# A change to a kernel

A Trainium2 kernel in raw Bass. Each change is traced through the code before it is run; then its result is given, and at the end why.

## The inputs

From the reference program:

~~~python
kernel_name = 'mk_adj_resnorm_d4_adj_64_10cda7'
~~~

The reference program's inputs, by name, type and shape:

~~~text
x: float32 [4096, 64]
adj: float32 [4096, 4096]
L0_gnn_weight: float32 [4, 64, 64]
L1_gnn_W_gat: float32 [64, 64]
L1_gnn_a_gat: float32 [128, 1]
L1_gnn_w_ih_e: float32 [192, 128]
L1_gnn_w_hh_e: float32 [192, 64]
L1_gnn_b_ih_e: float32 [192]
L1_gnn_b_hh_e: float32 [192]
L1_gnn_w_ih_n: float32 [192, 64]
L1_gnn_w_hh_n: float32 [192, 64]
L1_gnn_b_ih_n: float32 [192]
L1_gnn_b_hh_n: float32 [192]
L2_gnn_weight: float32 [64, 64]
L2_gnn_bias: float32 [64]
L3_gnn_weight: float32 [64, 64]
L3_gnn_bias: float32 [64]
~~~

## The kernel

This version passes the check below. Parts that the changes do not touch are left out, as marked.

~~~python
from contextlib import ExitStack
import numpy as np
import concourse.bass as bass
from concourse import mybir
ALU = mybir.AluOpType
ACT = mybir.ActivationFunctionType
AX_X = mybir.AxisListType.X
F32 = mybir.dt.float32
BF16 = mybir.dt.bfloat16
I16 = mybir.dt.int16
U8 = mybir.dt.uint8
P = 128
N = 4096
F = 64
NB = N // P
QC = 1024
NQ = N // QC
GB = 4
NS = NB // GB
HALF = 512
CB = QC // P
RING = 4
SLOTS = NQ * NS
# ... lines 24 to 29 left out
CODE_SCALE = 2.0 ** 27
# ... lines 31 to 38 left out
def adjacency_stack(nc, adjT, x, xT, cheb_w, gatWT, gat_a2, wieT, wheT, bie, bhe, winT, whnT, bin_, bhn,
                    w2, b2, w3, b3, out):
    adj_slots = adjT.rearrange("(g k p) (q c) -> p g k q c", k=GB, p=P, c=QC)
    codes_dram = nc.dram_tensor("codes", [SLOTS, 2, P, GB * HALF], U8, kind="Internal").ap()
    ctx = ExitStack()
    with ctx:
# ... lines 45 to 48 left out
        ps = ctx.enter_context(nc.psum_tensor("ps", [P, 8, HALF], F32))
        WORK = 26 * 1024
        ring = sb("ring", [P, RING, GB, QC])
# ... lines 52 to 55 left out
        turn_in = sb("turn_in", [P, QC])
# ... lines 57 to 60 left out
        work = sb("work", [P, WORK])
# ... lines 62 to 75 left out
        w_hid = sb("w_hid", [F + 1, 2, 4 * F])
# ... lines 77 to 87 left out
        def carve(words, reset=None):
            if reset is not None:
                at[0] = reset
            a = at[0]
            at[0] += words
            assert at[0] <= WORK, at[0]
            return work[:, a:a + words]
# ... lines 95 to 99 left out
        sets = [carve(2 * GB * QC // 2) for _ in range(2)]
        signs = sets[1].bitcast(BF16).rearrange("p (t k c) -> p t k c", t=2, k=GB)
        linked_in = sets[0][:, GB * HALF:2 * GB * HALF].bitcast(BF16).rearrange("p (q h c) -> p q h c", q=NQ, h=2)
        mask, later = (w[:, 0:GB * HALF].bitcast(BF16).rearrange("p (t k c) -> p t k c", t=2, k=GB) for w in sets)
        xT_parts = [w[0:F, GB * HALF:2 * GB * HALF] for w in sets]
        codes = carve(2 * GB * HALF // 4).bitcast(U8).rearrange("p (t k c) -> p t k c", t=2, k=GB)
        row_sum = carve(NQ * QC).rearrange("p (q c) -> p q c", c=QC)
        count_in = carve(QC)
        spare = work[:, WORK - 2 * GB * QC:WORK].rearrange("p (r k c) -> p r k c", r=2, k=GB)
        assert at[0] <= WORK - 2 * GB * QC
        more_words = carve(2 * 2 * QC // 2, 0)
        less_words = carve(2 * 2 * QC // 2)
        negs_words = carve(2 * 2 * QC)
        more, less = (w.bitcast(BF16).rearrange("p (t k c) -> p t k c", t=2, k=2) for w in (more_words, less_words))
        negs = negs_words.rearrange("p (t k c) -> p t k c", t=2, k=2)
        parts2 = carve(NB * 3 * F // 2).bitcast(BF16).rearrange("p (b n) -> p b n", n=3 * F)
        hid = carve(CB * 8 * F).rearrange("p (c g n) -> p c g n", c=CB, g=2)
        parts = carve(NB * 3 * F // 2).bitcast(BF16).rearrange("p (b n) -> p b n", n=3 * F)
        weighted_in = carve(QC)
        hT = carve(QC)[0:F + 1, :]
        h2T = carve(HALF)
        own = carve(GB * P).rearrange("p (k c) -> p k c", k=GB)
        shares = carve(CB * P).rearrange("p (c n f) -> p c n f", c=CB, n=2)
# ... lines 123 to 130 stand in the diff
        U_COLS = 128
        KD = F + 5
        ROWS = 96
        fold_hi = carve(4 * HALF, 0).rearrange("p (i c) -> p i c", c=HALF)
        aggT = carve(N // 2)
        angles = carve(3 * QC).rearrange("p (u c) -> p u c", u=3)
        fold_odd = carve(8 * HALF).rearrange("p (i c) -> p i c", c=HALF)
        assert at[0] == 11 * QC
# ... lines 139 to 145 left out
        logs = [stage_words[:], carve(QC), turn_in[:]]
        kc, kx = stats[:, 4, :], stats[:, 6, :]
        fold_lo = Y[:].rearrange("p b f -> p (b f)").rearrange("p (i c) -> p i c", c=HALF)
# ... lines 149 to 151 left out
        sums2_in = [turn_in[:]] * 3 + [x_moved_words[:, 0:QC]]
        points = ring[:, 1, 2:4, :].rearrange("p k c -> p (k c)").rearrange("p (b f) -> p b f", f=F)
        rooms = [fold_odd[:, 4 * i:4 * i + 4, :].rearrange("p i c -> p (i c)").rearrange("p (b f) -> p b f", f=F)
                 for i in range(2)]
        def strip(quad):
            return ring[:, 2 + quad % 2].rearrange("p k (t c) -> p (k t) c", c=HALF)
        def strip_part(quad, t):
            return ring[:, 2 + quad % 2].rearrange("p k (i t c) -> p t (k i) c", i=2, t=2)[:, t]
        def own_blocks(slot, s):
            first = slot[:, 0, s * GB * P:(s * GB + 1) * P]
            return bass.AP(first.tensor, first.offset, [first.ap[0], (QC + P, GB), (1, P)])
# ... lines 163 to 175 left out
        units, off_units, own_units = [], [], []
        for five in range(UNITS // 5):
            for kind in "OODOD" if five < UNITS // 5 - 1 else "OOODD":
                left, stream = (off_left, off_units) if kind == "O" else (own_left, own_units)
# ... lines 180 to 183 left out
        for stream in (off_units, own_units):
# ... lines 185 to 188 left out
        for stream in (off_units, own_units):
# ... lines 190 to 194 left out
        for u in units:
            u.sums = 4 if u.off else 5
            u.edges = ring[:, 0, u.place % 4, :] if u.off else ring[:, 1, u.place % 2, :]
        for u in off_units:
# ... lines 199 to 201 left out
        quad_ends = [u.n for u in off_units if u.place % GB == GB - 1]
# ... lines 203 to 228 left out
        L2_TILES += [(Q, s) for Q in (2, 3) for s in range(NS)]
        def ends_at(Q):
            return L2_TILES.index((Q, NS - 1))
        SUM_AT, READ_AT, SPREAD_AT = (15, 17, 25), (17, 19, 27), (18, 20, 28)
        TURN_AT, OUT_AT = (22, 23, 30), (24, 25)
# ... lines 234 to 240 stand in the diff
        loaded = [sem(f"loaded{r}") for r in range(RING)]
        consts_in = sem("consts_in")
        x_in = sem("x_in")
        tile_in = [sem(f"tile_in{r}") for r in range(RING0)]
        xT_in = [sem(f"xT_in{i}") for i in range(2)]
# ... lines 246 to 281 left out
        pair_used = sem("pair_used")
# ... lines 283 to 305 left out
        code_loaded = [sem(f"code_loaded{r}") for r in range(4)]
        decay_used = sem("decay_used")
        decay_dve = sem("decay_dve")
        decay_act = sem("decay_act")
        decay_pool = sem("decay_pool")
# ... lines 311 to 354 left out
        size_act = sem("size_act")
        size_ready = sem("size_ready")
        far_squared = sem("far_squared")
        centred = sem("centred")
        spread_summed = sem("spread_summed")
# ... lines 360 to 366 stand in the diff
            def __init__(self, t):
                self.t = t
                self.p, rest = divmod(t, SLOTS)
                self.turn, self.s = t // NS, t % NS
                q = rest // NS
# ... lines 372 to 378 left out
                self.ranked = self.t if self.p == 0 else self.t - SLOTS if self.p == 2 else None
                self.half = self.p // 2
                self.rows = ((0,), (1, 2), (3,))[self.p]
        tiles = [Tile(t) for t in range(3 * SLOTS)]
# ... lines 383 to 385 left out
        for a in tiles:
            want = (a.q, a.g)
            if a.t % SLOTS == 0:
# ... lines 389 to 401 left out
            a.room = ring[:, a.slot] if a.slot < RING else spare[:, a.slot - RING]
        slot_after = last_use[0:RING]
        def waits_for_tile(eng, a):
            eng.wait_ge(tile_in[a.slot], a.arrived)
        def loads(q, s):
            return (q * 2 + s // RING + 1) * 16
# ... lines 408 to 410 left out
        def _(sp):
            def wait_for_last_use(t):
                sp.wait_ge(tile_multiplied, t + 1)
                sp.wait_ge(tile_masked, t + 1)
                if t >= SLOTS:
                    sp.wait_ge(tile_signed, min(t + 1 - SLOTS, SLOTS))
            for a in tiles:
# ... lines 418 to 421 left out
                sp.dma_start(a.room, adj_slots[:, a.g:a.g + 1, :, a.q:a.q + 1, :].rearrange(
                    "p a k b c -> p (a k) (b c)")).then_inc(tile_in[a.slot], 16)
                if a.t == 2:
                    for i in range(2):
                        sp.dma_start(xT_parts[i], xT[:, i * (N // 2):(i + 1) * (N // 2)]).then_inc(xT_in[i], 16)
            for q in range(NQ):
                for s in range(NS):
                    r, g = s % RING, source_group(q, s)
                    if q == 0 and s < RING:
                        wait_for_last_use(slot_after[s])
                    else:
                        sp.wait_ge(pair_used, q * PAIRS + (2 + 2 * (s - RING + 1)))
                    sp.dma_start(ring[:, r], adj_slots[:, g:g + 1, :, q:q + 1, :].rearrange(
# ... lines 435 to 448 stand in the diff
                r = u.place // 2 % 2
                b = u.J * CB + u.k
                src = adj_slots[:, b // GB:b // GB + 1, b % GB:b % GB + 2, u.I:u.I + 1, :].rearrange(
                    "p a k b c -> p (a k) (b c)")
                sp.dma_start(ring[:, 0, 2 * r:2 * r + 2], src).then_inc(edges_in[0][r], 16)
            def load_own(u):
                src = adj_slots[:, u.rows // GB:u.rows // GB + 1, u.rows % GB, u.I:u.I + 1, :].rearrange(
                    "p a b c -> p (a b c)")
                sp.dma_start(u.edges, src).then_inc(edges_in[1][u.place % 2], 16)
            def load_strip(quad):
                J, I = units[quad_ends[quad]].J, units[quad_ends[quad]].I
                for t in range(2):
                    first = t * HALF + quad % 2 * 2 * P
# ... lines 462 to 475 stand in the diff
            for done, kind, i in sorted(turns):
                if kind == 0:
                    sp.wait_ge(gathered, done)
                    load_own(own_units[i])
                if kind == 1:
                    sp.wait_ge(gathered, done)
                    load_off(off_units[i])
                if kind == 2:
                    sp.wait_ge(mirror_weighted, 2 * GB * (i - 1))
                    load_strip(i)
        @block.gpsimd
        def _(pool):
            steps = [0]
            def step(ins):
                steps[0] += 1
                ins.then_inc(pool_steps, 1)
                pool.wait_ge(pool_steps, steps[0])
# ... lines 493 to 515 left out
            step(nc.gpsimd.memset(code_bias[:], MAX_NEIGH - CODE_BIAS))
            step(nc.gpsimd.memset(later_or_self[:], -1.0))
            step(nc.gpsimd.affine_select(out=later_or_self[:], in_=later_or_self[:], compare_op=ALU.is_gt, fill=0.0,
                                         base=0, pattern=[[-1, P]], channel_multiplier=1))
            diagonal(later_or_self[:], 0, CODE_BIAS, P)
# ... lines 521 to 529 stand in the diff
                pool.wait_ge(ut_copied, 4 + h)
                nc.gpsimd.tensor_scalar(signs_w[:, cols], UT[F:F + 3, cols], -FAR / DIST_SCALE, None,
                                        ALU.mult).then_inc(last_signs_copied, 1)
                pool.wait_ge(vt_tail_copied, 4 + h)
                pool.wait_ge(last_signs_copied, 2 * h + 1)
# ... lines 535 to 547 left out
        def _(pe):
# ... lines 549 to 577 left out
            def count(a):
                u = a.t % 2
                pe.wait_ge(tile_signed, a.t - SLOTS + 1)
                if a.s == 0:
                    if a.turn == NQ:
                        pe.wait_ge(codes_made, 2 * SLOTS)
                    else:
                        pe.wait_ge(counts_copied, a.turn - NQ)
                for h in range(2):
                    for k in range(GB):
                        mm = nc.tensor.matmul(ps[k * 32:(k + 1) * 32, 6 + h, :], ones[:],
                                              signs[:, u, k, h * HALF:(h + 1) * HALF], start=a.s == 0,
# ... lines 590 to 610 left out
            for a in tiles:
# ... lines 612 to 621 left out
                for pair in range(2):
                    for h in range(2):
                        start, stop = a.s == 0 and pair == 0, a.s == NS - 1 and pair == 1
                        cols = slice(h * HALF, (h + 1) * HALF)
# ... lines 626 to 632 left out
                if a.t == 2 * SLOTS:
# ... lines 634 to 644 left out
            pe.wait_ge(row_added, 4 * SLOTS)
            pe.wait_ge(codes_made, 4 * SLOTS)
# ... lines 647 to 655 left out
            pe.sem_inc(pair_used, 2)
# ... lines 657 to 682 left out
            def hidden(n, blocks):
                pe.wait_ge(sums_weighted, n + 1)
                pe.wait_ge(scores_read, n + 1)
                for c in blocks:
# ... lines 687 to 689 left out
                    nc.tensor.matmul(ps[:, bank, :], hT[:, cols], w_hid[:].rearrange("p g n -> p (g n)"),
# ... lines 691 to 709 left out
            for q in range(NQ):
                for m in range(PAIRS):
                    s, pair = divmod(m, 2)
                    g, r = source_group(q, s), s % RING
# ... lines 714 to 730 left out
                    for i in range(2):
# ... lines 732 to 735 left out
                        for h in range(2):
                            cols = slice(h * HALF, (h + 1) * HALF)
                            if start and q:
                                pe.wait_ge(sums_copied[h], 2 * q - 1)
                            nc.tensor.matmul(ps[0:F, h, :], rows, ring[:, r, k, cols], start=start, stop=stop)
# ... lines 741 to 749 left out
                    mm.then_inc(pair_used, 1)
            def decayed(i):
                Q, s = L2_TILES[i]
                pe.wait_ge(part_made[1][2], s // 2 + 1)
                pe.wait_ge(decay_act, i + 1)
                pe.wait_ge(decay_pool, i + 1)
                if dve_decays(i + 1):
                    pe.wait_ge(decay_dve, dve_decays(i + 1))
                if s == 0 and Q < 2:
                    for copied in sums_copied:
                        pe.wait_ge(copied, 2 * NQ)
                if s == 0 and Q == 2:
                    pe.wait_ge(hid_read, NB)
# ... lines 763 to 775 stand in the diff
                mm.then_inc(decay_used, 1)
            def fold_sums(Q):
                pe.wait_ge(sum2_copied, 2 * (Q + 1))
                for c in range(CB):
                    mm = nc.tensor.matmul(ps[:, FOLD_BANKS[Q], c * F:(c + 1) * F], sums2_in[Q][:, c * P:(c + 1) * P],
# ... lines 781 to 793 left out
            def turn_last_nodes(h):
                if h == 0:
                    pe.wait_ge(ext_ready, NQ)
                    pe.wait_ge(moved_kept, NQ - 1)
                else:
                    wait_for_copies(4)
                for c in range(GB):
                    mm = nc.tensor.transpose(ps[:, 7, c * P:(c + 1) * P], U[:, 3 * CB + h * GB + c, :], ident[:])
# ... lines 802 to 818 stand in the diff
                if u.n >= 2:
                    pe.wait_ge(sum_made, u.n - 1)
                for h in range(2):
                    cols = slice(u.I * QC + h * HALF, u.I * QC + (h + 1) * HALF)
                    mm = nc.tensor.matmul(ps[:, u.banks + h, :], UT[:, u.rows * P:(u.rows + 1) * P], VT[:, cols],
                                          start=True, stop=True)
                mm.then_inc(dist_ready, 1)
            def push_apart(u):
# ... lines 827 to 831 left out
                for h in range(2):
                    cols = slice(u.I * QC + h * HALF, u.I * QC + (h + 1) * HALF)
# ... lines 834 to 859 left out
            def gather(u):
# ... lines 861 to 867 left out
                for h in range(2):
                    mm = nc.tensor.matmul(ps[h * F:(h + 1) * F, u.sums, :], points[:, u.rows, :],
                                          u.edges[:, h * HALF:(h + 1) * HALF], start=u.first, stop=u.last)
# ... lines 871 to 886 left out
            for i in range(12, SLOTS - 1):
                decayed(i)
# ... lines 889 to 892 left out
                if i == SLOTS - 3:
                    distances(units[0])
            for n in range(LAST_PERIOD):
# ... lines 896 to 911 left out
                if n == 0:
                    decayed(SLOTS - 1)
# ... lines 914 to 918 left out
            for n in range(NQ):
                for j in range(GB):
                    for h in range(2):
                        cols = slice(n * HALF + j * P, n * HALF + (j + 1) * P)
# ... lines 923 to 925 left out
        def copy_product(act, n):
# ... lines 927 to 930 left out
            nc.scalar.activation(turn_in[:, HALF:QC], ps[:, last.banks + 1, :], ACT.Copy).then_inc(product_copied, 1)
        def split_act(act):
            for t in range(NQ + 2):
                for m in range(3):
                    n = t - m
                    if 0 <= n < NQ:
# ... lines 937 to 942 left out
                        nc.scalar.activation(parts[:, blocks, m * F:(m + 1) * F], rest, ACT.Copy).then_inc(
# ... lines 944 to 948 left out
        def _(act):
# ... lines 950 to 960 left out
            for g, (wT, b_in, b_hid) in enumerate(((wheT, bie, bhe), (whnT, bin_, bhn))):
                put(w_hid[0:F, g, 0:2 * F], wT[:, 0:2 * F])
                put(w_hid[0:F, g, 3 * F:4 * F], wT[:, 2 * F:3 * F])
                put(bias_tmp[F:F + 1, 2 * g, :], b_in)
                put(bias_tmp[F:F + 1, 2 * g + 1, :], b_hid)
# ... lines 966 to 970 left out
            def make_codes(a):
# ... lines 972 to 974 left out
                for i, (bank, k) in enumerate(((6, 2), (2, 0))):
                    act.wait_ge(rank_ready, 2 * a.ranked + i + 1)
                    nc.scalar.activation(codes[:, u, k:k + 2, :].rearrange("p k c -> p (k c)"),
                                         ps[:, bank:bank + 2, :].rearrange("p k c -> p (k c)"), ACT.Relu,
                                         bias=code_bias[:], scale=1.0).then_inc(codes_made, 1)
# ... lines 980 to 982 left out
            def make_signs(a):
                u = a.t % 2
                waits_for_tile(act, a)
                if a.t - SLOTS >= 2:
                    act.wait_ge(counts_made, a.t - SLOTS - 1)
                else:
                    act.wait_ge(first_read, 5)
                    act.wait_ge(rank_ready, 2 * SLOTS)
# ... lines 991 to 993 left out
            def copy_counts(n):
# ... lines 995 to 997 left out
                nc.scalar.activation(count_in, ps[:, 6:8, :].rearrange("p h c -> p (h c)"), ACT.Copy).then_inc(
# ... lines 999 to 1009 left out
            for u in range(2):
                act.wait_ge(codes_stored[u], SLOTS * 16)
# ... lines 1012 to 1014 left out
            act.preload_act_table_set("exp_and_others")
            def copy_sums(n):
                act.wait_ge(pair_used, (n + 1) * PAIRS + 2)
                if n:
                    act.wait_ge(hid_ready, n * CB)
                nc.scalar.activation(weighted_in[:, HALF:QC], ps[:, 1, :], ACT.Copy).then_inc(sums_copied[1], 1)
                nc.scalar.activation(turn_in[:, HALF:QC], ps[:, 3, :], ACT.Copy).then_inc(sums_copied[1], 1)
            def copy_h(n):
# ... lines 1023 to 1025 left out
                nc.scalar.activation(hT[0:F, :], ps[0:F, 6:8, :].rearrange("p h c -> p (h c)"), ACT.Copy).then_inc(
                    hT_copied, 1)
            def exps(n):
                act.wait_ge(gate_steps, n * GATE_STEPS + 11)
                nc.scalar.activation(small[:, 4], small[:, 2], ACT.Exp).then_inc(exps_made, 1)
                nc.scalar.activation(small[:, 5, :, 0], small[:, 3, :, 1], ACT.Exp).then_inc(exps_made, 1)
            def read_hidden(n, blocks):
                if n:
                    act.wait_ge(layer1_sum, n)
                for c in blocks:
                    act.wait_ge(hid_ready, n * CB + c + 1)
                    halves = ps[:, 5 + c % 3, :].rearrange("p (g n) -> p g n", g=2)
                    nc.scalar.activation(hid[:, c, :, 0:2 * F], halves[:, :, 0:2 * F], ACT.Tanh, scale=0.5)
                    nc.scalar.activation(hid[:, c, :, 2 * F:4 * F], halves[:, :, 2 * F:4 * F], ACT.Copy).then_inc(
                        hid_read, 1)
            def new_state(n):
                act.wait_ge(new_raw, n + 1)
                nc.scalar.activation(gate[:], gate[:], ACT.Tanh).then_inc(new_made, 1)
# ... lines 1044 to 1047 left out
            def copy_rows(n):
# ... lines 1049 to 1051 left out
                nc.scalar.activation(h2T, ps[:, 4, :], ACT.Copy).then_inc(h2T_copied, 1)
            def read_supports(n):
# ... lines 1054 to 1056 left out
                nc.scalar.activation(support[:].rearrange("p c f -> p (c f)"), ps[:, 4, :], ACT.Copy,
                                     scale=CODE_SCALE).then_inc(support_read, 1)
            def part2(n, m):
                blocks = slice(n * CB, (n + 1) * CB)
                if m:
                    act.wait_ge(rest_made[1][m - 1], n + 1)
                else:
# ... lines 1064 to 1069 stand in the diff
                    act.wait_ge(loaded[s % RING], loads(q, s))
                    if s < 2:
                        act.wait_ge(diag_cut, q * 2 + s + 1)
                    act.wait_ge(pair_used, q * PAIRS + m + 1)
                    nc.scalar.activation(negs[:, pair], ring[:, s % RING, 2 * pair:2 * pair + 2, :], ACT.Relu,
                                         scale=-1.0).then_inc(negs_made, 1)
# ... lines 1076 to 1087 left out
                    if q >= 2 and m == 11:
                        read_supports(q - 2)
                        part2(q - 2, 0)
                    if q and m == 11:
                        read_hidden(q - 1, range(4, CB))
                    if q >= 2 and m == 13:
                        part2(q - 2, 1)
                    if q and m == 15:
# ... lines 1096 to 1109 stand in the diff
                    act.wait_ge(sum2_turned, Q)
                else:
                    act.wait_ge(hid_ready, NB)
                nc.scalar.activation(sums2_in[Q][:, HALF:QC], ps[:, 2 * Q + 1, :], ACT.Copy).then_inc(sum2_copied, 1)
            def root2(g):
# ... lines 1115 to 1119 left out
                nc.scalar.activation(stats[:, 5, blocks], stats[:, 4, blocks], ACT.Exp, scale=-0.5).then_inc(
                    root2_made, 1)
            def copy_nodes(n):
                act.wait_ge(vt_copied, n + 1)
                cols = slice(n * QC, (n + 1) * QC)
                banks = ps[:, 2 * n:2 * n + 2, :].rearrange("p h c -> p (h c)")
                nc.scalar.activation(UT[:, cols], banks[0:ROWS], ACT.Copy, scale=-2.0 * DIST_SCALE).then_inc(
                    ut_copied, 1)
                nc.scalar.activation(VT[F:ROWS, cols], banks[MOVE:U_COLS], ACT.Copy).then_inc(vt_tail_copied, 1)
                nc.scalar.activation(signs_w[:, cols], banks[F:F + 3], ACT.Copy, scale=2.0 * FAR).then_inc(
                    signs_copied, 1)
# ... lines 1131 to 1163 stand in the diff
                    copy_sums2(SUM_AT.index(i))
                if i in ROOT_AT:
                    root2(ROOT_AT.index(i))
                if i - 1 in OUT_AT:
                    copy_nodes(OUT_AT.index(i - 1))
            def copy_last_nodes(h):
                act.wait_ge(vt_copied, 4 + h)
                cols = slice(3 * QC + h * HALF, 3 * QC + (h + 1) * HALF)
                nc.scalar.activation(UT[:, cols], ps[0:ROWS, 7, :], ACT.Copy, scale=-2.0 * DIST_SCALE).then_inc(
                    ut_copied, 1)
                nc.scalar.activation(VT[F:ROWS, cols], ps[MOVE:U_COLS, 7, :], ACT.Copy).then_inc(vt_tail_copied, 1)
            def raise_dist(u):
# ... lines 1176 to 1178 left out
                nc.scalar.activation(u.log, ps[:, u.banks:u.banks + 2, :].rearrange("p h c -> p (h c)"),
                                     ACT.Relu, bias=DIST_SCALE, scale=1.0).then_inc(raised, 1)
            raise_dist(units[0])
            for n in range(LAST_PERIOD):
                v = unit_at(n - 1)
                if v:
                    act.wait_ge(sum_made, v.n + 1)
                    nc.scalar.activation(v.angle, v.angle, ACT.Ln, bias=1.0, scale=2.0 / DIST_SCALE).then_inc(
                        angle_made, 1)
                u = unit_at(n)
                if u:
                    act.wait_ge(prod_made, u.n + 1)
                    nc.scalar.activation(u.log, u.log, ACT.Ln, bias=TINY_PROD, scale=1.0).then_inc(log_made, 1)
# ... lines 1192 to 1197 left out
                    nc.scalar.activation(u.angle, u.log, ACT.Exp, scale=0.5).then_inc(root_made, 1)
                if unit_at(n + 1):
                    raise_dist(units[n + 1])
                if u:
                    nc.scalar.activation(u.log, u.log, ACT.Exp, scale=-0.5).then_inc(inv_made, 1)
# ... lines 1203 to 1210 left out
            def scale_sums(n):
                act.wait_ge(sums_read, n + 1)
                act.wait_ge(scales_made, 1)
                for c in range(CB):
                    b = n * CB + c
                    ins = nc.scalar.activation(Y[:, b, :], ps[:, 2 * n + c // GB, c % GB * P + F:(c % GB + 1) * P],
                                               ACT.Copy, scale=kc[:, b:b + 1])
# ... lines 1218 to 1223 left out
            def size_roots(i):
# ... lines 1225 to 1228 left out
                nc.scalar.activation(stats[:, 2, two], stats[:, 3, two], ACT.Exp, scale=-0.5).then_inc(size_act, 1)
            def size_decay(i):
                two = slice(2 * i * CB, 2 * (i + 1) * CB)
                act.wait_ge(size_ready, i + 1)
                nc.scalar.activation(stats[:, 3, two], stats[:, 1, two], ACT.Exp, scale=-2.0).then_inc(size_act, 1)
# ... lines 1234 to 1237 left out
            def scale_rows(n):
                act.wait_ge(spread_summed, n + 1)
                blocks = slice(n * CB, (n + 1) * CB)
                nc.scalar.activation(stats[:, 7, blocks], stats[:, 7, blocks], ACT.Ln, bias=EPS,
                                     scale=1.0 / F).then_inc(root_act, 1)
                act.wait_ge(root_act, 2 * n + 1)
                nc.scalar.activation(stats[:, 8, blocks], stats[:, 7, blocks], ACT.Exp, scale=-0.5).then_inc(
                    root_act, 1)
                act.wait_ge(root_act, 2 * n + 2)
                for b in range(n * CB, (n + 1) * CB):
                    ins = nc.scalar.activation(X[:, b, :], Y[:, b, :], ACT.Copy, scale=stats[:, 8, b:b + 1])
# ... lines 1249 to 1270 left out
        def _(dve):
# ... lines 1272 to 1274 left out
                def step(ins):
                    n[0] += 1
                    ins.then_inc(s, 1)
                    dve.wait_ge(s, base + n[0])
# ... lines 1279 to 1281 left out
                def step(ins):
                    count[0] += 1
                    ins.then_inc(norm0_steps, 1)
                    dve.wait_ge(norm0_steps, (n - 1) * NORM_SUMS + count[0])
# ... lines 1286 to 1308 left out
            def make_weights():
# ... lines 1310 to 1315 left out
                V.tensor_scalar(turn_w[:, 1, F:P], cheb_sb[:, 2, :], 2.0, None, ALU.mult)
                V.tensor_scalar(turn_w[:, 2, F:P], cheb_sb[:, 3, :], 2.0, None, ALU.mult)
                for g in range(2):
                    V.memset(w_hid[0:F, g, 2 * F:3 * F], 0.0)
# ... lines 1320 to 1326 stand in the diff
                dve.drain().then_inc(weights_made, 1)
            def read_first(n):
                dve.wait_ge(first_ready, n + 1)
                V.tensor_tensor(Y[:, n * 8:(n + 1) * 8, :], ps[:, 4 + n % 2, :].rearrange("p (c f) -> p c f", f=F),
                                X[:, n * 8:(n + 1) * 8, :], ALU.add).then_inc(first_read, 1)
# ... lines 1332 to 1340 left out
            def copy_product_dve(n):
# ... lines 1342 to 1345 left out
                V.tensor_copy(turn_in[:, 0:HALF], ps[:, last.banks, :]).then_inc(product_copied, 1)
# ... lines 1347 to 1379 left out
            def make_masks(a):
# ... lines 1381 to 1383 left out
                if n == SLOTS:
                    dve.wait_ge(counts_made, SLOTS)
                first = a.half * HALF
                V.tensor_scalar(mask[:, u], a.room[:, :, first:first + HALF], 0.0, None, ALU.not_equal).then_inc(
# ... lines 1388 to 1449 left out
            def gate_step(n, first):
                count = [first]
                def step(ins):
                    count[0] += 1
                    ins.then_inc(gate_steps, 1)
                    dve.wait_ge(gate_steps, n * GATE_STEPS + count[0])
                return step
            def row_step(l, n, first):
                count = [first]
                def step(ins):
                    count[0] += 1
                    ins.then_inc(row_steps[l], 1)
                    dve.wait_ge(row_steps[l], n * (7 - l) + count[0])
                return step
            def copy_sums(n):
                dve.wait_ge(pair_used, (n + 1) * PAIRS + 2)
                if n:
                    dve.wait_ge(hid_ready, n * CB)
                V.tensor_copy(weighted_in[:, 0:HALF], ps[:, 0, :]).then_inc(sums_copied[0], 1)
                V.tensor_copy(turn_in[:, 0:HALF], ps[:, 2, :]).then_inc(sums_copied[0], 1)
# ... lines 1470 to 1476 stand in the diff
                dve.wait_ge(diag_steps, 4 * (n + 1))
                if n == 0:
                    dve.wait_ge(rows_read, 1)
                V.tensor_scalar(own_link[:, :, 0], diag[:, blocks], 0.0, None, ALU.is_gt).then_inc(degree_steps, 1)
                V.tensor_scalar(own_link[:, :, 1], diag[:, blocks], 0.0, None, ALU.is_lt).then_inc(degree_steps, 1)
# ... lines 1482 to 1484 left out
            def score_gate(n):
                step = gate_step(n, 0)
                blocks = slice(n * CB, (n + 1) * CB)
                dve.wait_ge(degree_steps, 3 * (n + 1))
                dve.wait_ge(scores_ready, n + 1)
                V.tensor_copy(scores, ps[:, 5, 0:2 * CB].rearrange("p (c n) -> p c n", n=2)).then_inc(scores_read, 1)
                dve.wait_ge(scores_read, n + 1)
                step(V.tensor_copy(num, degrees[:, blocks, :]))
                step(V.tensor_scalar(linked, num, 0.0, None, ALU.is_gt))
                step(V.scalar_tensor_tensor(e, scores, LEAK, scores, ALU.mult, ALU.max))
                step(V.tensor_tensor(e, e, linked, ALU.mult))
                step(V.tensor_scalar(linked, linked, NEG_INF, -NEG_INF, ALU.mult, ALU.add))
                step(V.tensor_tensor(e, e, linked, ALU.add))
                step(V.tensor_reduce(top[:, :, 0], e, AX_X, ALU.max))
                step(V.tensor_scalar(top[:, :, 0], top[:, :, 0], -NEG_INF, None, ALU.max))
                step(V.tensor_tensor(e, e, top[:, :, 0:1].broadcast_to([P, CB, 2]), ALU.subtract))
                step(V.tensor_scalar(top[:, :, 1], top[:, :, 0], -1.0, -NEG_INF, ALU.mult, ALU.add))
                step(V.tensor_reduce(z[:, :, 0], num, AX_X, ALU.add))
            def share_gate(n):
                step = gate_step(n, 11)
                step(V.tensor_scalar(z[:, :, 0], z[:, :, 0], -1.0, float(N), ALU.mult, ALU.add))
                dve.wait_ge(exps_made, 2 * (n + 1))
                step(V.tensor_tensor(z[:, :, 0], z[:, :, 0], ex0[:, :, 0], ALU.mult))
                step(V.tensor_tensor(wt, ex, num, ALU.mult))
                step(V.tensor_reduce(z[:, :, 1], wt, AX_X, ALU.add))
                step(V.tensor_tensor(z[:, :, 0], z[:, :, 0], z[:, :, 1], ALU.add))
                step(V.reciprocal(z[:, :, 1], z[:, :, 0]))
                step(V.tensor_tensor(wt, ex, z[:, :, 1:2].broadcast_to([P, CB, 2]), ALU.mult))
                V.tensor_copy(shares.rearrange("p c n f -> p (c n) f"), wt.rearrange("p c n -> p (c n)").unsqueeze(
                    2).broadcast_to([P, 2 * CB, F])).then_inc(shares_made, 1)
            def weigh_sums(n):
                dve.wait_ge(shares_spread, n + 1)
                V.tensor_tensor(weighted_in, weighted_in, ps[:, 6:8, :].rearrange("p h c -> p (h c)"),
                                ALU.mult).then_inc(sums_weighted, 1)
# ... lines 1519 to 1540 stand in the diff
                V.tensor_tensor(Y[:, blocks, :], gate[:, :, 0, :], X[:, blocks, :], ALU.add).then_inc(layer1_sum, 1)
            def centre_rows(l, n):
                step = row_step(l, n, 0)
                blocks = slice(n * CB, (n + 1) * CB)
                dve.wait_ge(layer1_sum if l == 1 else bias_added, n + 1)
# ... lines 1546 to 1563 left out
            def rest2(n, m):
                blocks = slice(n * CB, (n + 1) * CB)
                dve.wait_ge(part_made[1][m], n + 1)
                if m:
                    dve.wait_ge(rest_made[1][0], n + 1)
                V.tensor_tensor(support[:], support[:], parts2[:, blocks, m * F:(m + 1) * F], ALU.subtract).then_inc(
                    rest_made[1][m], 1)
            for q in range(NQ):
                for m in range(PAIRS):
                    s, pair = divmod(m, 2)
                    r = s % RING
                    dve.wait_ge(loaded[r], loads(q, s))
                    if s < 2 and pair == 0:
                        mine = own_blocks(ring[:, r], s)
# ... lines 1578 to 1587 left out
                    edges = ring[:, r, 2 * pair:2 * pair + 2, :]
                    dve.wait_ge(pair_used, q * PAIRS + m + 1)
# ... lines 1590 to 1599 left out
                    if q and m == 3:
                        score_gate(q - 1)
                    if q >= 2 and m == 4:
                        centre_rows(1, q - 2)
                    if q and m == 5:
                        share_gate(q - 1)
# ... lines 1606 to 1609 left out
                    if q and m == 8:
                        weigh_sums(q - 1)
                    if m == 9:
                        cut_own_edges(q)
                    if q >= 2 and m == 12:
                        rest2(q - 2, 0)
                    if q and m == 13:
                        reset_gate(q - 1)
                    if q and m == 14:
                        raw_gate(q - 1)
                    if q >= 2 and m == 14:
                        rest2(q - 2, 1)
                    if q and m == 15:
# ... lines 1623 to 1630 stand in the diff
                if Q:
                    dve.wait_ge(sum2_turned, Q)
                else:
                    dve.wait_ge(hid_ready, NB)
                V.tensor_copy(sums2_in[Q][:, 0:HALF], ps[:, 2 * Q, :]).then_inc(sum2_copied, 1)
            def scale2(g):
                count = [g * SCALE2_STEPS]
                def step(ins):
                    count[0] += 1
                    ins.then_inc(scale2_steps, 1)
                    dve.wait_ge(scale2_steps, count[0])
# ... lines 1642 to 1669 left out
            def copy_nodes(n):
                dve.wait_ge(uv_ready, n + 1)
                V.tensor_copy(VT[0:F, n * QC:(n + 1) * QC],
                              ps[0:F, 2 * n:2 * n + 2, :].rearrange("p h c -> p (h c)")).then_inc(vt_copied, 1)
            def copy_last_nodes(h):
                dve.wait_ge(uv_ready, 4 + h)
                V.tensor_copy(VT[0:F, 3 * QC + h * HALF:3 * QC + (h + 1) * HALF], ps[0:F, 7, :]).then_inc(vt_copied, 1)
            def read_sums2(Q):
                dve.wait_ge(sum2_turned, Q + 1)
                blocks = slice(Q * CB, (Q + 1) * CB)
                V.tensor_tensor(Y[:, blocks, :], ps[:, FOLD_BANKS[Q], :].rearrange("p (c f) -> p c f", f=F), Y[:, blocks, :],
                                ALU.add).then_inc(sum2_read, 1)
                dve.wait_ge(sum2_read, Q + 1)
                V.tensor_tensor(Y[:, blocks, :], Y[:, blocks, :], b2_sb[:].unsqueeze(1).broadcast_to(wide),
                                ALU.add).then_inc(bias_added, 1)
# ... lines 1685 to 1697 stand in the diff
            rest2(2, 1)
            update_gate(3)
            join_gate(3)
            end_gate(3)
            centre_rows(1, 3)
# ... lines 1703 to 1713 stand in the diff
                    copy_sums2(SUM_AT.index(i))
                if i in READ_AT:
                    read_sums2(READ_AT.index(i))
                if i in SPREAD_AT:
                    row_spread(2, SPREAD_AT.index(i))
# ... lines 1719 to 1742 left out
            def add_direct(u):
                dve.wait_ge(gathered, u.n + 1)
                wait_for_sums()
                sums = aggT[:, u.I * HALF:(u.I + 1) * HALF]
                V.tensor_tensor(sums, sums, ps[:, u.sums, :], ALU.add).then_inc(direct_added, 1)
                sums_added[0] += 1
            def add_mirror(quad, u):
                dve.wait_ge(mirrored, quad + 1)
                wait_for_sums()
                first = u.J * HALF + quad % 2 * 2 * P
# ... lines 1753 to 1776 left out
            for n in range(LAST_PERIOD):
# ... lines 1778 to 1805 left out
                if n == 3:
                    dve.wait_ge(decay_used, SLOTS)
# ... lines 1808 to 1907 left out
        def _(sp):
            for n in range(NQ):
                blocks = slice(n * CB, (n + 1) * CB)
                sp.wait_ge(rows_out, n + 1)
                sp.dma_start(out[:, blocks, :], X[:, blocks, :]).then_inc(out_stored, 16)
            sp.wait_ge(out_stored, NQ * 16)
# ... lines 1914 to 1942 left out
~~~

## The check

Each version is built for the chip and then run in the instruction-level simulator with its race detector on. The run must end, and the outputs must be finite and agree with the reference within bounds. A version can fail by a data race, a semaphore race, a deadlock, NaN or inf, wrong values, a read of memory that it has not written, or a refusal by the build. The simulator fills memory that was never written with NaN and refuses most reads of bytes that still belong to an earlier tile.

## Change 1, to the kernel above

~~~diff
--- before.py
+++ after.py
@@ -123,8 +123,10 @@
         small = carve(16 * 2 * CB).rearrange("p (i c n) -> p i c n", i=16, c=CB)
         gate_words = carve(CB * 2 * F)
         gate = gate_words.rearrange("p (c g f) -> p c g f", c=CB, g=2)
-        code_in = negs_words.bitcast(U8).rearrange("p (r h k c) -> p r h k c", r=4, h=2, k=GB)
-        decay = [w.bitcast(I16).rearrange("p (k c) -> p k c", k=GB) for w in (more_words, less_words)]
+        code_in = ring[:, 0].rearrange("p k c -> p (k c)").bitcast(U8).rearrange("p (r h k c) -> p r h k c", r=4, h=2, k=GB)
+        decay_rooms = [work[:, WORK - 2 * QC:WORK], ring[:, 1, 0:2, :].rearrange("p k c -> p (k c)"), more_words, less_words]
+        decay = [w.bitcast(I16).rearrange("p (k c) -> p k c", k=GB) for w in decay_rooms]
+        DECAYS = len(decay)
         support = room_f
         square_rooms = [None, gate_words[:, 0:CB * F].rearrange("p (c f) -> p c f", f=F), room_f[:]]
         MOVE = 96
@@ -234,7 +236,14 @@
         FOLD_BANKS = (0, 2, 4, 7)
         GROUPS = ((0, 1), (2,), (3,))
         ROOT_AT, SCALE_AT = (21, 29), (22, 30)
-        ACT_ONLY = 8
+        ACT_ONLY = 12
+        def wait_for_room(eng, i):
+            if i == 1:
+                eng.wait_ge(pair_used, 2 + 2 * (SLOTS - RING + 2))
+            if i in (2, 3):
+                eng.wait_ge(pair_used, 2 + 2 * SLOTS)
+            if i >= DECAYS:
+                eng.wait_ge(decay_used, i - DECAYS + 1)
         def dve_decays(i):
             return max(i - ACT_ONLY, 0)
         block = ctx.enter_context(nc.Block())
@@ -360,7 +369,7 @@
         root_act = sem("root_act")
         rows_out = sem("rows_out")
         N_PUTS = 20
-        GATE_STEPS = 25
+        GATE_STEPS = 24
         SCALE2_STEPS = 18
         NORM_SUMS = 5
         class Tile:
@@ -435,14 +444,16 @@
                         "p a k b c -> p (a k) (b c)")).then_inc(loaded[r], 16)
             for u in range(2):
                 sp.wait_ge(codes_stored[u], SLOTS * 16)
-            sp.wait_ge(pair_used, 2 + 2 * SLOTS)
+            def wait_for_codes_read(n):
+                sp.wait_ge(decay_act, n)
+                sp.wait_ge(decay_pool, n)
+                if dve_decays(n):
+                    sp.wait_ge(decay_dve, dve_decays(n))
+            sp.wait_ge(pair_used, 2 + 2 * (SLOTS - RING + 1))
             for i, (Q, s) in enumerate(L2_TILES):
                 r = i % RING
                 if i >= RING:
-                    sp.wait_ge(decay_act, i - RING + 1)
-                    sp.wait_ge(decay_pool, i - RING + 1)
-                    if dve_decays(i - RING + 1):
-                        sp.wait_ge(decay_dve, dve_decays(i - RING + 1))
+                    wait_for_codes_read(i - RING + 1)
                 src = codes_dram[Q * NS + s:Q * NS + s + 1].rearrange("a h p n -> p (a h) n")
                 sp.dma_start(code_in[:, r].rearrange("p h k c -> p h (k c)"), src).then_inc(code_loaded[r], 16)
             def load_off(u):
@@ -462,14 +473,16 @@
                     src = adj_slots[:, I * 2:(I + 1) * 2, :, J:J + 1, first:first + 2 * P].rearrange(
                         "p g k b c -> p (g k) (b c)")
                     sp.dma_start(strip_part(quad, t), src).then_inc(strip_in[quad % 2], 16)
-            sp.wait_ge(pair_used, 2 + 2 * (SLOTS - RING + 2))
-            for u in own_units[0:2]:
-                load_own(u)
-            for u in off_units[0:4:2]:
-                load_off(u)
             for r in (2, 3):
                 sp.wait_ge(pair_used, 2 + 2 * (SLOTS - RING + r + 1))
                 load_strip(r - 2)
+            wait_for_codes_read(SLOTS - 2)
+            load_off(off_units[0])
+            sp.wait_ge(decay_used, SLOTS - 2)
+            for u in own_units[0:2]:
+                load_own(u)
+            wait_for_codes_read(SLOTS)
+            load_off(off_units[2])
             turns = [(own_units[i - 2].n + 1, 0, i) for i in range(2, len(own_units))]
             turns += [(off_units[i - 3].n + 1, 1, i) for i in range(4, len(off_units), 2)]
             turns += [(quad_ends[q - 2] + 1, 2, q) for q in range(2, len(quad_ends))]
@@ -521,9 +534,8 @@
             pool.sem_inc(consts_made, 1)
             for i in range(SLOTS):
                 pool.wait_ge(code_loaded[i % RING], (i // RING + 1) * 16)
-                if i >= 2:
-                    pool.wait_ge(decay_used, i - 1)
-                nc.gpsimd.tensor_scalar(decay[i % 2][:, 3, :].rearrange("p (h c) -> p h c", h=2),
+                wait_for_room(pool, i)
+                nc.gpsimd.tensor_scalar(decay[i % DECAYS][:, 3, :].rearrange("p (h c) -> p h c", h=2),
                                         code_in[:, i % RING, :, 3, :], 128.0, None, ALU.mult).then_inc(decay_pool, 1)
             def copy_last_signs(h):
                 cols = slice(3 * QC + h * HALF, 3 * QC + (h + 1) * HALF)
@@ -763,13 +775,13 @@
                     pe.wait_ge(support_read, NQ)
                 for k in range(GB):
                     for h in range(2):
-                        w = decay[i % 2][:, k, h * HALF:(h + 1) * HALF].bitcast(BF16)
+                        w = decay[i % DECAYS][:, k, h * HALF:(h + 1) * HALF].bitcast(BF16)
                         nc.tensor.matmul(ps[:, 2 * Q + h, :], parts2[:, s * GB + k, 0:2 * F], w,
                                          start=s == 0 and k == 0, stop=False)
                 for k in (0, 2):
                     for h in range(2):
                         for t in range(2):
-                            w = decay[i % 2][:, k + t, h * HALF:(h + 1) * HALF].bitcast(BF16)
+                            w = decay[i % DECAYS][:, k + t, h * HALF:(h + 1) * HALF].bitcast(BF16)
                             mm = nc.tensor.matmul(ps[t * F:(t + 1) * F, 2 * Q + h, :],
                                                   parts2[:, s * GB + k + t, 2 * F:3 * F], w,
                                                   start=False, stop=s == NS - 1 and k == 2)
@@ -802,17 +814,20 @@
                 mm.then_inc(uv_ready, 1)
             turn_h(3)
             score(3)
-            decayed(0)
+            for i in range(3):
+                decayed(i)
             spread_shares(3)
+            decayed(3)
             turn_rows(2)
-            decayed(1)
             hidden(3, range(4))
             supports(2)
             hidden(3, range(4, CB))
-            for i in range(2, 12):
+            for i in range(4, 10):
                 decayed(i)
             turn_rows(3)
+            decayed(10)
             supports(3)
+            decayed(11)
             def distances(u):
                 if u.first:
                     wait_for_copies(COPIED[u.I])
@@ -1064,6 +1079,13 @@
                     act.wait_ge(support_read, n + 1)
                 nc.scalar.activation(parts2[:, blocks, m * F:(m + 1) * F], support[:], ACT.Copy).then_inc(
                     part_made[1][m], 1)
+            def make_decays(i):
+                blocks = 3 if i < ACT_ONLY else 2
+                act.wait_ge(code_loaded[i % RING], (i // RING + 1) * 16)
+                wait_for_room(act, i)
+                nc.scalar.activation(decay[i % DECAYS][:, 0:blocks, :].rearrange("p k (h c) -> p k h c", h=2),
+                                     code_in[:, i % RING, :, 0:blocks, :].rearrange("p h k c -> p k h c"), ACT.Copy,
+                                     scale=128.0).then_inc(decay_act, 1)
             for q in range(NQ):
                 for m in range(PAIRS):
                     s, pair = divmod(m, 2)
@@ -1096,14 +1118,8 @@
                         new_state(q - 1)
                     if q >= 2 and m == 15:
                         part2(q - 2, 2)
-            def make_decays(i):
-                blocks = 3 if i < ACT_ONLY else 2
-                act.wait_ge(code_loaded[i % RING], (i // RING + 1) * 16)
-                if i >= 2:
-                    act.wait_ge(decay_used, i - 1)
-                nc.scalar.activation(decay[i % 2][:, 0:blocks, :].rearrange("p k (h c) -> p k h c", h=2),
-                                     code_in[:, i % RING, :, 0:blocks, :].rearrange("p h k c -> p k h c"), ACT.Copy,
-                                     scale=128.0).then_inc(decay_act, 1)
+                    if q == NQ - 1 and m in (12, 14):
+                        make_decays((m - 12) // 2)
             def copy_sums2(Q):
                 act.wait_ge(decay_used, ends_at(Q) + 1)
                 if Q:
@@ -1131,33 +1147,36 @@
                 nc.scalar.activation(signs_m[:, cols], banks[MOVE:MOVE + 3], ACT.Copy).then_inc(signs_copied, 1)
             copy_sums(3)
             copy_h(3)
-            make_decays(0)
+            make_decays(2)
+            make_decays(3)
             exps(3)
-            make_decays(1)
+            make_decays(4)
+            make_decays(5)
             root1(2)
+            act.preload_act_table_set("exp_and_others")
             copy_rows(2)
             read_hidden(3, range(4))
             read_supports(2)
             part2(2, 0)
             read_hidden(3, range(4, CB))
-            make_decays(2)
+            make_decays(6)
             part2(2, 1)
             new_state(3)
-            make_decays(3)
+            make_decays(7)
             part2(2, 2)
-            make_decays(4)
-            make_decays(5)
+            make_decays(8)
+            make_decays(9)
             root1(3)
             act.preload_act_table_set("natural_log_exp_and_others")
-            for i in range(6, 12):
-                make_decays(i)
+            make_decays(10)
             copy_rows(3)
             read_supports(3)
             part2(3, 0)
+            make_decays(11)
+            part2(3, 1)
             make_decays(12)
-            part2(3, 1)
+            part2(3, 2)
             make_decays(13)
-            part2(3, 2)
             for i in range(14, SLOTS):
                 make_decays(i)
                 if i in SUM_AT:
@@ -1320,7 +1339,8 @@
                     b_in, b_hid = bias_tmp[F:F + 1, 2 * g, :], bias_tmp[F:F + 1, 2 * g + 1, :]
                     V.tensor_tensor(w_hid[F:F + 1, g, 0:2 * F], b_in[:, 0:2 * F], b_hid[:, 0:2 * F], ALU.add)
                     V.tensor_copy(w_hid[F:F + 1, g, 2 * F:3 * F], b_in[:, 2 * F:3 * F])
-                    V.tensor_copy(w_hid[F:F + 1, g, 3 * F:4 * F], b_hid[:, 2 * F:3 * F])
+                    V.tensor_scalar(w_hid[F:F + 1, g, 3 * F:4 * F], b_hid[:, 2 * F:3 * F], 0.5, None, ALU.mult)
+                    V.tensor_scalar(w_hid[0:F, g, 3 * F:4 * F], w_hid[0:F, g, 3 * F:4 * F], 0.5, None, ALU.mult)
                 V.tensor_copy(spread[:, 0:F], fold[:])
                 V.memset(w2_sb[0:F, F:2 * F], 0.0)
                 V.memset(w2_sb[F:P, 0:F], 0.0)
@@ -1470,7 +1490,6 @@
             wide = [P, CB, F]
             scores, num, linked, e, top, ex, ex0, z, wt = (small[:, i] for i in (8, 0, 1, 2, 3, 4, 5, 6, 7))
             own_link = small[:, 9]
-            rz = hid[:, :, :, 0:2 * F].rearrange("p c g n -> p (c g) n")
             reset, update, new_in, new_hid = (hid[:, :, :, i * F:(i + 1) * F] for i in range(4))
             def cut_own_edges(n):
                 blocks = slice(n * CB, (n + 1) * CB)
@@ -1519,22 +1538,21 @@
             def reset_gate(n):
                 step = gate_step(n, 18)
                 dve.wait_ge(hid_read, (n + 1) * CB)
-                step(V.tensor_scalar(rz, rz, 0.5, 0.5, ALU.mult, ALU.add))
-                step(V.tensor_tensor(gate, reset, new_hid, ALU.mult))
+                step(V.scalar_tensor_tensor(gate, reset, 1.0, new_hid, ALU.add, ALU.mult))
             def raw_gate(n):
                 V.tensor_tensor(gate, gate, new_in, ALU.add).then_inc(new_raw, 1)
             def update_gate(n):
-                step = gate_step(n, 20)
+                step = gate_step(n, 19)
                 dve.wait_ge(new_made, n + 1)
                 hidden = X[:, n * CB:(n + 1) * CB, :].unsqueeze(2).broadcast_to([P, CB, 2, F])
                 step(V.tensor_tensor(new_hid, hidden, gate, ALU.subtract))
-                step(V.tensor_tensor(new_hid, new_hid, update, ALU.mult))
+                step(V.scalar_tensor_tensor(new_hid, update, 1.0, new_hid, ALU.add, ALU.mult))
             def join_gate(n):
-                step = gate_step(n, 22)
-                step(V.tensor_tensor(gate, gate, new_hid, ALU.add))
+                step = gate_step(n, 21)
+                step(V.scalar_tensor_tensor(gate, new_hid, 0.5, gate, ALU.mult, ALU.add))
                 step(V.tensor_tensor(gate[:, :, 0, :], gate[:, :, 0, :], gate[:, :, 1, :], ALU.add))
             def end_gate(n):
-                step = gate_step(n, 24)
+                step = gate_step(n, 23)
                 blocks = slice(n * CB, (n + 1) * CB)
                 step(V.tensor_tensor(gate[:, :, 0, :], gate[:, :, 0, :], diag[:, blocks].unsqueeze(2).broadcast_to(wide),
                                      ALU.mult))
@@ -1623,8 +1641,8 @@
                         update_gate(q - 1)
             def make_decays(i):
                 dve.wait_ge(code_loaded[i % RING], (i // RING + 1) * 16)
-                dve.wait_ge(decay_used, i - 1)
-                V.tensor_scalar(decay[i % 2][:, 2, :].rearrange("p (h c) -> p h c", h=2),
+                wait_for_room(dve, i)
+                V.tensor_scalar(decay[i % DECAYS][:, 2, :].rearrange("p (h c) -> p h c", h=2),
                                 code_in[:, i % RING, :, 2, :], 128.0, None, ALU.mult).then_inc(decay_dve, 1)
             def copy_sums2(Q):
                 dve.wait_ge(decay_used, ends_at(Q) + 1)
@@ -1685,13 +1703,13 @@
                 centre_rows(2, Q)
             copy_sums(3)
             join_gate(2)
+            score_gate(3)
             end_gate(2)
-            score_gate(3)
+            share_gate(3)
             centre_rows(1, 2)
             row_spread(1, 2)
-            share_gate(3)
+            weigh_sums(3)
             scale_rows1(2)
-            weigh_sums(3)
             rest2(2, 0)
             reset_gate(3)
             raw_gate(3)
@@ -1703,11 +1721,10 @@
             row_spread(1, 3)
             scale_rows1(3)
             V.memset(U[:, :, F:U_COLS], 0.0).then_inc(ext_steps, 1)
-            for i in range(ACT_ONLY, 13):
-                make_decays(i)
             rest2(3, 0)
+            make_decays(12)
+            rest2(3, 1)
             make_decays(13)
-            rest2(3, 1)
             for i in range(14, SLOTS):
                 make_decays(i)
                 if i in SUM_AT:
~~~

### Trace

**Step 1. Inventory of the hunks.**
- Hunk 1: `code_in` moves from `negs_words` to `ring[:, 0]`. `decay` grows from 2 rooms to 4: the tail of `work`, `ring[:, 1, 0:2]`, `more_words` and `less_words`. `DECAYS` = 4.
- Hunk 2: `ACT_ONLY` goes 8 -> 12, and `wait_for_room` appears (semaphores `pair_used`, `decay_used`).
- Hunk 3: `GATE_STEPS` goes 25 -> 24.
- Hunks 4 and 5 (sp): the waits before code loads and own and off edges change, and the order changes.
- Hunk 6 (pool): room index and wait.
- Hunks 7 and 8 (pe): room index, and `decayed(0..11)` is regrouped around `spread_shares`, `turn_rows`, `supports`.
- Hunks 9 to 11 (act): `make_decays` moves above the loop, two calls go inside it at q=3, and the tail is reordered.
- Hunk 12 (dve): `w_hid` columns 3F:4F are halved, weights and bias.
- Hunks 13 and 14: `rz` is dropped, and reset, update, join and end gates are rewritten with step bases 18, 19, 21, 23.
- Hunk 15: DVE `make_decays` uses the room wait.
- Hunks 16 and 17: the DVE tail order changes, with `score_gate(3)` now before `end_gate(2)`; the DVE decays 8..11 are gone.

**Step 2. Sizes of the new rooms.** `ring[:, 0]` holds 4*1024 fp32 = 16384 bytes per partition. `code_in` needs 4*2*4*512 = 16384 bytes. Each decay room is 2048 words = 8192 bytes, and [4, 1024] of I16 is 8192 bytes. The layer-1 carves total 2048+2048+4096+3072+4096+3072+1024+1024+512+512+1024+256+1024 = 23808 words. The tail room begins at 26624-2048 = 24576, so it touches none of them. Some carves of the later layout are left out, so its use of the tail is not visible.

**Step 3. When does ring slot 0 become free?** SLOTS = 32, and `pair_used` begins with `pe.sem_inc(pair_used, 2)`. Slot 0 last holds tile 28 (q=3, s=4), whose second pair brings the count to 2+58 = 60. SP waits for `2 + 2 * (SLOTS - RING + 1)` = 60. Room 1 waits for 2+2*30 = 62, which is tile 29 in slot 1. Rooms 2 and 3 wait for 66, all pairs. These thresholds match the last readers.

**Step 4. Reuse of rooms and edges.** For i=4, `wait_for_room` asks `decay_used` >= 1, which is the end of `decayed(0)`, the last reader of room 0. For i=31 it asks 28, which is tile 27 in room 3. Code slot r is `ring[:, 0, r]`. `load_off(off_units[0])` overwrites slots 0 and 1, whose last codes are 28 and 29, and `wait_for_codes_read(30)` covers them, with `dve_decays(30)` = 18 for DVE tiles 12..29. `off_units[2]` waits for 32. Own edges overwrite room 1, last used by tile 29, and `decay_used` >= 30 covers that.

**Step 5. Do the early decays on ACT block the loop?** At q=3, m=12, `make_decays(0)` needs code slot 0, hence `pair_used` 60, hence pair m=9. ACT has already emitted negs through m=12. At m=14 room 1 needs 62, pair m=11, also behind ACT's place. No cycle comes from these. In the tail, `make_decays(4)` needs `decayed(0)`, which PE now issues before `spread_shares(3)`. `decayed(0)` needs both engines' `copy_sums(3)`, which come first in both tails.

**Step 6. Gate arithmetic.** `hid` holds tanh in its first two blocks. Halving the weights and bias of the last block gives new_hid/2, and (tanh+1)*new_hid/2 is the old product. `update_gate` now yields (tanh+1)*(h-n), and `join_gate` multiplies by 0.5 and adds n. The values agree. `scalar_tensor_tensor` takes one scalar and two SBUF tensors, as elsewhere in the kernel.

**Step 7. Does 24 equal the steps?** `score_gate` has 11, `share_gate` 7 (sum 18), `reset_gate` 1 (19), `update_gate` 2 (21), `join_gate` 2 (23), `end_gate` 1 (24). The bases 0, 11, 18, 19, 21, 23 agree. The old sum was 11+7+2+2+2+1 = 25. No unseen increments of `gate_steps` are therefore needed to account for the constant.

**Step 8. Do the calls run in the order of those bases?** The helper is:
`ins.then_inc(gate_steps, 1)` and then `dve.wait_ge(gate_steps, n * GATE_STEPS + count[0])`.
The wait is absolute, so group n must be complete before the first step of n+1. The new tail is `copy_sums(3)`, `join_gate(2)`, `score_gate(3)`, `end_gate(2)`, `share_gate(3)`. The question is whether `score_gate(3)` still finds 72 on the counter when it begins.

By hand: groups 0 and 1 give 48. Group 2 gets score 11 -> 59, share 7 -> 66, reset 1 -> 67, and update 2 -> 69 at q=3, m=15. `join_gate(2)` gives 70 and 71, and its own waits, 2*24+22 = 70 and 71, pass. `end_gate(2)`, which would make 72, has not been issued.

`score_gate(3)` waits for `degree_steps` and `scores_ready`, copies the scores, and runs `step(V.tensor_copy(num, ...))`. Its increment makes `gate_steps` 72. Its wait asks for 3*24+1 = 73. The counter stays at 72, because the next increment, whether the second score step or `end_gate(2)`, stands behind this wait on the same DVE stream.

**Step 9. Could another engine supply the missing one?** ACT only waits on `gate_steps`, in `exps(3)`, for 3*24+11 = 83. The exact balance in step 7, for the old constant as well as the new, leaves no foreign increment. In the old tail `end_gate(2)` came before `score_gate(3)`, giving 75 before a wait for 76, so the old order fed the wait and the new one starves it. ACT then stops in `exps(3)`, and PE stops for the shares in `spread_shares(3)`. Neither can release DVE.

**Step 10. Remaining places.** The DVE decays begin at 12, after `rest2(3, 0)`, and ACT's `make_decays(11)` covers three blocks, so the split agrees. The regrouped PE calls cover 0..11 once. `root1(2)` is followed by a reload of the exp set before `read_hidden(3, ...)` uses Tanh. The order within the unprinted part of `L2_TILES` is not visible and does not bear on the stall.

**Step 11. Weighing.** The visible room hand-overs close, and the unseen later use of the `work` tail is only a possibility. The stall in `score_gate(3)` occurs on every schedule: 72 against 73, with the only supplier behind the wait. The forecast is that the run stops without end on the DVE stream.

Verdict before the run: it deadlocks (chance of passing: 3 in 100).

### Result

The version deadlocked.

~~~text
DeadlockException: Deadlock detected!
simulate(): machine quiescent with 52 timeline(s) still parked — deadlock:
  core 0 I-12873: parked on SemWait { wait: SyncWait { sync_type: semaphore, id: 173, ant_name: Some("gate_steps"), wait_mode: sem_ge_imm, wait_value: Some(73), wait_reg: None }, receive_overhead_ns: 7 }
  core 0 I-438: parked on SemWait { wait: SyncWait { sync_type: semaphore, id: 194, ant_name: Some("decay_act"), wait_mode: sem_ge_imm, wait_value: Some(5), wait_reg: None }, receive_overhead_ns: 0 }
  core 0 I-5913: parked on SemWait { wait: SyncWait { sync_type: semaphore, id: 168, ant_name: Some("shares_made"), wait_mode: sem_ge_imm, wait_value: Some(4), wait_reg: None }, receive_overhead_ns: 29 }
[cut]
~~~

## Trying a fix

Step 8 found it: I-12873 is `score_gate(3)` parked on `gate_steps` 73, with `end_gate(2)` behind it; I-5913 awaits the fourth `shares_made`. The list is cut. This repair completes group 2 first; moving one call keeps the 24 steps and all bases.

~~~diff
--- before.py
+++ after.py
@@ -1704,6 +1704,6 @@
             copy_sums(3)
             join_gate(2)
+            end_gate(2)
             score_gate(3)
-            end_gate(2)
             share_gate(3)
             centre_rows(1, 2)
~~~

`end_gate(2)` brings `gate_steps` to 72, so `score_gate(3)` meets 73 through 83, `exps(3)` runs and `share_gate(3)` releases `spread_shares(3)`. The swap adds no step and no space. What remains is what the stall hid: the decay room in the tail of `work` against left-out later carves, and the regrouped decays. The printed hand-overs close, so passing is likely. Chance of passing: 82 in 100.

The patched version passed the check.

The run confirms that the stall is gone and that the left-out carves and regrouped decays upset nothing in this check; the patched version was not run on a chip. The patch cures the fault: group 2 completes before group 3 starts counting. It gives up one part of the change, `score_gate(3)` ahead of `end_gate(2)`. No other printed call breaks the counter's order; the calls of `join_gate` and `end_gate` for groups 0 and 1 stand in left-out lines, and the passing run bears out that both groups are complete in time. No hunk was tested alone.

## Why change 1 failed

The deciding rule comes from the code: `gate_steps` is waited on at absolute values, so each group has to be complete before the next begins. Before the change, the call order alone protected these lines, with `end_gate(2)` ahead of `score_gate(3)`. A chip would hang too, since the Trainium skill's page on debugging hangs names unsatisfiable semaphore waits as a cause. Not run on a chip.

The trace in hindsight. The forecast was right. Step 8 decided it. Step 7 made it safe by recounting the steps of a group, and step 9 excluded another supplier.

The single step that step 7 gives `end_gate` is printed in the diff, and `GATE_STEPS` = 24 with base 23 agrees with it. The patched version settles the doubts on the `work` tail and on the `L2_TILES` order for this check. The trace named no second fault, and the run showed none.

To carry over. When calls are reordered on one engine and their helper waits on a shared counter at absolute values such as `n * GATE_STEPS + count[0]`, add up the counter at each call in the new order and check that every earlier group is complete before the next group's first wait.
